# A change to a kernel

A Trainium2 kernel in raw Bass. Each change is traced through the code before it is run; then its result is given, and at the end why.

## The inputs

The reference program's inputs, by name, type and shape:

~~~text
L0_attn_X: float32 [2, 1024, 128]
L0_attn_W_qkv: float32 [128, 3072]
L0_attn_W_out: float32 [1024, 128]
L0_ffn_norm_weight: float32 [128]
L0_ffn_router_w: float32 [8, 128]
L0_ffn_sw1: float32 [128, 512]
L0_ffn_sb1: float32 [512]
L0_ffn_sw2: float32 [512, 128]
L0_ffn_sb2: float32 [128]
L0_ffn_ew1: float32 [8, 128, 512]
L0_ffn_eb1: float32 [8, 512]
L0_ffn_ew2: float32 [8, 512, 128]
L0_ffn_eb2: float32 [8, 128]
L1_attn_Wq: float32 [2048, 128]
L1_attn_Wk: float32 [2048, 128]
L1_attn_Wv: float32 [2048, 128]
L1_attn_Wo: float32 [128, 2048]
L1_attn_lambda_q1: float32 [8, 128]
L1_attn_lambda_k1: float32 [8, 128]
L1_attn_lambda_q2: float32 [8, 128]
L1_attn_lambda_k2: float32 [8, 128]
L1_attn_rms_scale: float32 [256]
L1_ffn_w1_w: float32 [512, 128]
L1_ffn_w1_s: float32 [512]
L1_ffn_w2_w: float32 [512, 128]
L1_ffn_w2_s: float32 [512]
L1_ffn_h1_w: float32 [512, 512]
L1_ffn_h1_s: float32 [512]
L1_ffn_h2_w: float32 [512, 512]
L1_ffn_h2_s: float32 [512]
L1_ffn_w3_w: float32 [128, 512]
L1_ffn_w3_s: float32 [128]
~~~

## The kernel

This version passes the check below. Parts that the changes do not touch are left out, as marked.

~~~python
import math
from contextlib import ExitStack
import concourse.bass as bass
from concourse import mybir
F32 = mybir.dt.float32
F32R = mybir.dt.float32r
ALU = mybir.AluOpType
ACT = mybir.ActivationFunctionType
AX = mybir.AxisListType
P = 128
EPS_LN = 1e-5
EPS_RMS0 = 1e-8
# ... lines 13 to 16 left out
def sandwich_kernel(nc, t, out):
    B, SEQ, D = t["x"].shape
    TOK = B * SEQ
    NT = TOK // P
    NC = TOK // BANK
    TPC = BANK // P
    KT = SEQ // P
    H0, DH0 = t["l0_wv"].shape[0], 64
# ... lines 25 to 28 left out
    HID = t["ffn0_w1"].shape[2]
    HT = HID // P
    SLOTS = B * KT
    assert D == P and B == 2 and KT == 8 and SEQ == 2 * BANK and HT == 4
    ctx = ExitStack()
    with ctx:
        def sem(name):
            return ctx.enter_context(nc.semaphore(name))
        def sb_in(scope):
            used = [0]
            def buffer(name, shape, dt=F32):
# ... lines 40 to 49 left out
                return scope.enter_context(nc.sbuf_tensor(name, shape, dt))
# ... lines 51 to 56 left out
        ps_s = ctx.enter_context(nc.psum_tensor("ps_s", [P, 2, 2, BANK], F32))
        ps_t = ctx.enter_context(nc.psum_tensor("ps_t", [P, 2, BANK], F32))
        ps_o = ctx.enter_context(nc.psum_tensor("ps_o", [P, BANK], F32))
        ps_m = ctx.enter_context(nc.psum_tensor("ps_m", [P, BANK], F32))
        sb = sb_in(ctx)
        X = sb("X", [P, NT, D])
# ... lines 63 to 67 left out
        mv = sb("mv", [P, 4, TPC, 2])
        rstd = sb("rstd", [P, 4, TPC])
        xhat = sb("xhat", [P, TPC, D])
# ... lines 71 to 76 stand in the diff
        sb = sb_in(scope)
        a0_wqk_raw = sb("a0_wqk_raw", [P, 2 * DH0])
        a0_wqk_hi = sb("a0_wqk_hi", [P, 2 * DH0], F32R)
# ... lines 80 to 97 left out
        a0_sum = sb("a0_sum", [P, 4])
        a0_rsum = sb("a0_rsum", [P, 4])
# ... lines 100 to 102 left out
        sb = sb_in(scope)
# ... lines 104 to 128 left out
        sb = sb_in(scope)
        WC = 4 * DH1 + DV1
        PAIR = 2 * P
# ... lines 132 to 172 left out
        sb = sb_in(scope)
# ... lines 174 to 180 left out
        assert f1_w.shape[1] <= 4 * SEQ + 2 * KT * D
        scope.close()
        f1_w12 = f1_w[:, 0:2 * HID].rearrange("p (w n) -> p w n", w=2)
        f1_wh = f1_w[:, 2 * HID:2 * HID + 2 * HT * HID].rearrange("p (w k n) -> p w k n", w=2, k=HT)
        f1_w3 = f1_w[:, 2 * HID + 2 * HT * HID:].rearrange("p (k n) -> p k n", k=HT)
        x_dram = t["x"].rearrange("b (t p) d -> p (b t) d", p=P)
# ... lines 187 to 193 stand in the diff
            "a0_q_copied", "a0_kh_copied", "a0_kl_copied", "a0_wq_scaled", "a0_wv_hi", "a0_wv_lo",
            "f0_comb_ready", "f0_combT_in", "f0_combT_ready", "f0_small_loaded", "f0_bias_in", "f0_nT_ready",
            "f0_logits", "f0_exped", "f0_w1_hi_ready", "f0_shared", "f0_w1_lo_ready", "f0_w2_first_loaded",
# ... lines 197 to 199 left out
            "a1_wv_hi", "a1_wv_split", "a1_wo_scaled", "a1_xh_ready", "a1_xk_ready", "a1_q_in", "a1_q_hi", "a1_q_lo",
# ... lines 201 to 208 left out
        def from0(count):
            return max(count, 0) if isinstance(count, int) else count
# ... lines 211 to 219 left out
        class Count:
            def __init__(self):
                self.base, self.n = 0, 0
            def next(self):
                self.n += 1
                return self.base + self.n
# ... lines 226 to 231 left out
        dve_steps = Count()
# ... lines 233 to 235 left out
        NORM_F0 = NORM_A0 + 2 * NC
        NORM_A1 = NORM_F0 + 2 * NC
        NORM_F1 = NORM_A1 + 2 * NC
        def norm_stats(dve, n, par, src):
            for i in range(TPC):
                ins = dve.bn_stats(stats[:, par, i, :], src(i))
            ins.then_inc(S["dve_step"], 1)
            dve.wait_ge(S["dve_step"], dve_steps.next())
            dve.sem_inc(S["waited"], 1)
            for i in range(TPC):
                ins = dve.bn_aggr(mv[:, par, i, :], stats[:, par, i, :])
            ins.then_inc(S["norm_var"], 1)
        def norm_apply(dve, n, par, src, dst):
            dve.wait_ge(S["norm_rstd"], n + 1)
            for i in range(TPC):
                ins = dve.tensor_scalar(dst(i), src(i), mv[:, par, i, 0:1], rstd[:, par, i:i + 1],
                                        ALU.subtract, ALU.mult)
            return ins
        def pool_rsqrt(pool, dst, src, eps):
            pool.tensor_scalar(dst, src, eps, None, ALU.add).then_inc(S["pool_step"], 1)
            pool.wait_ge(S["pool_step"], pool_steps.next())
            pool.sem_inc(S["waited"], 1)
            return pool.tensor_tensor(dst, dst, minus_half[:, 0:dst.shape[-1]], ALU.pow)
        def norm_rstd(pool, n, par):
            pool.wait_ge(S["norm_var"], n + 1)
            pool.sem_inc(S["waited"], 1)
            pool_rsqrt(pool, rstd[:, par, :], mv[:, par, :, 1], EPS_LN).then_inc(S["norm_rstd"], 1)
        def norm_rstd_rms(pool, n, par):
            pool.wait_ge(S["norm_var"], n + 1)
            pool.sem_inc(S["waited"], 1)
            pool.tensor_scalar(rstd[:, par, :], mv[:, par, :, 1], 1 + EPS_RMS0, EPS_LN * EPS_RMS0, ALU.mult, ALU.add)\
                .then_inc(S["pool_step"], 1)
            pool.wait_ge(S["pool_step"], pool_steps.next())
            pool.sem_inc(S["waited"], 1)
            pool.tensor_tensor(rstd[:, par, :], rstd[:, par, :], minus_half[:, 0:TPC], ALU.pow)\
                .then_inc(S["norm_rstd"], 1)
        def add_and_norm(dve, n, c, src, dst):
            norm_stats(dve, n, 0, src)
            norm_apply(dve, n, 0, src, lambda i: tile(xhat, i)).then_inc(S["dve_step"], 1)
            dve.wait_ge(S["dve_step"], dve_steps.next())
            dve.sem_inc(S["waited"], 1)
            xc = X[:, bass.ds(c * TPC, TPC), :]
            dve.tensor_tensor(xc, xc, xhat[:, :, :], ALU.add).then_inc(S["dve_step"], 1)
            dve.wait_ge(S["dve_step"], dve_steps.next())
            dve.sem_inc(S["waited"], 1)
            x_tile = lambda i: X[:, bass.ds(c * TPC + i, 1), :]
            norm_stats(dve, n + 1, 1, x_tile)
            return norm_apply(dve, n + 1, 1, x_tile, dst)
        def norm_pair(dve, stage, n, c, src):
            for i in range(2):
                par = c + i
                x_tile = lambda k: tile(X, (c + i) * TPC + k)
# ... lines 288 to 291 left out
                elif stage == 1:
                    norm_apply(dve, n + i, par, from_tile, staged).then_inc(S["dve_step"], 1)
                    dve_steps.next()
                elif stage == 2:
                    if i == 0:
                        dve.wait_ge(S["dve_step"], dve_steps.base + dve_steps.n)
                    xc = X[:, (c + i) * TPC:(c + i + 1) * TPC, :]
                    dve.tensor_tensor(xc, xc, xst[i][:, :, :], ALU.add).then_inc(S["dve_step"], 1)
                    dve_steps.next()
                elif stage == 3:
                    if i == 0:
                        dve.wait_ge(S["dve_step"], dve_steps.base + dve_steps.n)
                    norm_stats(dve, n + 2 + i, par, x_tile)
                else:
                    norm_apply(dve, n + 2 + i, par, x_tile, staged).then_inc(S["xst_ready"], 1)
        def tile(buf, i):
            return buf[:, bass.ds(i, 1), :]
# ... lines 309 to 311 left out
        def turn_pe(pe, k, c, src, bank=None):
            bank = ps_t[:, c % 2, :] if bank is None else bank
            pe.wait_ge(S["x_lo"], from0(k - 1))
# ... lines 315 to 322 left out
        def turn_dve(dve, k, c, src):
            dve.wait_ge(S["x_hi"], k + 1)
            cols = slice(c * BANK, (c + 1) * BANK)
            dve.tensor_tensor(xT_lo[:, cols], src, xT_hi[:, cols], ALU.subtract).then_inc(S["x_lo"], 1)
# ... lines 327 to 334 left out
        def input_dve(dve):
            dve.memset(ones[:, :], 1.0)
            dve.memset(Y[:, :, :], 0.0).then_inc(S["y_zero"], 1)
# ... lines 338 to 342 left out
            for c in range(NC):
                dve.wait_ge(S["x_turned"], from0(c - 1))
                norm_apply(dve, NORM_IN + c, c, lambda i: tile(X, c * TPC + i), lambda i: tile(xst[c % 2], i))\
                    .then_inc(S["xst_ready"], 1)
                if c < 2:
                    x_stats(c + 2)
                else:
                    turn_dve(dve, TURN_IN + c - 2, c - 2, ps_t[:, c % 2, :])
# ... lines 351 to 356 stand in the diff
            pool.memset(ident[:, :], 0.0).then_inc(S["ident_ready"], 1)
            pool.wait_ge(S["ident_ready"], 1)
            pool.affine_select(out=ident[:, :], in_=ident[:, :], compare_op=ALU.not_equal, fill=1.0, base=0,
                               pattern=[[-1, P]], channel_multiplier=1).then_inc(S["ident_ready"], 1)
            pool.wait_ge(S["ident_ready"], 2)
            pool.sem_inc(S["waited"], 1)
            pool.tensor_scalar(ident_r[:, :], ident[:, :], 1.0, 0.0, ALU.mult, ALU.add).then_inc(S["ident_ready"], 1)
            for c in range(NC):
                norm_rstd(pool, NORM_IN + c, c)
        def input_sp(sp):
            for c in range(NC):
                sp.dma_start(X[:, c * TPC:(c + 1) * TPC, :], x_dram[:, c * TPC:(c + 1) * TPC, :])\
                    .then_inc(S["x_loaded"][c], 16)
# ... lines 370 to 380 stand in the diff
        def a0_piece(j, s, first, last):
            piece = A0_PIECES[j].get(s)
            if piece is None or (first and piece[0] == "out" and j == 0) or (last and j == 1 and s in A0_NEXT):
                return None
            return piece
        def a0_splits(p, j, s, last):
# ... lines 387 to 401 stand in the diff
            def pair(p, first, last):
                for j in range(2):
                    body(p, j, p * 2 + j, first and j == 0, last and j == 1)
            heads(eng, H0 // 2, pair)
        def first_bank(i):
            return ps_s[:, i % 4 // 2, i % 2, :]
        def a0_pe_split(pe, piece, ps_m=ps_m):
            kind, b, half = piece
            if kind == "v":
                for i in range(TPC):
                    x = slice(b * SEQ + half * BANK + i * P, b * SEQ + half * BANK + (i + 1) * P)
                    dst = ps_m[:, i * P:(i + 1) * P]
# ... lines 414 to 422 left out
        def a0_pe_out(pe, p, block):
            pe.wait_ge(S["a0_o_out"], p * 8 + (4 + block + 1))
            for i in range(TPC):
                queries = slice(i * P, (i + 1) * P)
                pe.matmul(ps_m[:, queries], a0_o[block][:, queries], a0_wo[0][:, :], start=True, stop=False)
                ins = pe.matmul(ps_m[:, queries], a0_o2[block % 2][:, queries], a0_wo[1][:, :], start=False, stop=True)
            ins.then_inc(S["a0_out_in"], 1)
        def a0_pe_turn(pe, g, q):
            pe.wait_ge(S["a0_p_normed"], g + 1)
            for half in range(2):
                pe.wait_ge(S["a0_pt_lo"], from0(2 * g + (half - 1)))
                for j in range(4):
                    k0 = (half * 4 + j) * P
                    ins = pe.transpose(ps_t[:, half, j * P:(j + 1) * P].bitcast(F32R), a0_pr[q % 4][:, k0:k0 + P],
                                       ident_r[:, :])
                ins.then_inc(S["a0_turned"], 1)
        def a0_pe_pv(pe, n, j, of_head, quarter):
            if quarter == 0:
                pe.wait_ge(S["a0_pt_lo"], 8 * n + 8)
                pe.wait_ge(S["a0_o_out"], n)
            b, par = of_head // 2, of_head % 2
            for kt in range(2 * quarter, 2 * quarter + 2):
                pe.matmul(ps_o[:, :], a0_v[b][:, kt, j, :], a0_pth[par][:, kt, :], start=kt == 0, stop=False)
                ins = pe.matmul(ps_o[:, :], a0_v[b][:, kt, j, :], a0_ptl[par][:, kt, :], start=False, stop=kt == KT - 1)
            if quarter == 3:
                ins.then_inc(S["a0_pv"], 1)
        def a0_pe(pe):
# ... lines 450 to 453 left out
            def body(p, j, h, first, last):
                for s in range(SLOTS):
# ... lines 456 to 460 left out
                    pe.wait_ge(S["a0_exped"], from0(g - 1))
# ... lines 462 to 468 left out
                    if piece is not None:
                        a0_bank_free(pe, p, j, s, first, last)
                        if piece[0] == "out":
                            if piece[1] == 0:
                                pe.wait_ge(S["a0_wo_loaded"], p * 32 + 32)
                            a0_pe_out(pe, p + (j - 1), piece[1])
                        else:
                            if piece[0] == "v" and s == 2:
                                pe.wait_ge(S["a0_wv_lo"], p + 1)
# ... lines 478 to 495 stand in the diff
                    pe.wait_ge(S["a0_out_added"], 2 * H0 - 2)
                    a0_pe_out(pe, H0 // 2 - 1, 2)
            f0_pe_turn(pe, 0)
            pe.wait_ge(S["a0_out_added"], 2 * H0 - 1)
            a0_pe_out(pe, H0 // 2 - 1, 3)
        def a0_act_split(act, count, piece, ps_m=ps_m):
            kind, b, half = piece
            cols = slice(half * BANK, (half + 1) * BANK)
            act.wait_ge(S["a0_split_in"], count)
            if kind == "v":
                src = ps_m[:, :].rearrange("p (t j c) -> p t j c", j=2, c=DH0)
# ... lines 507 to 510 left out
        def a0_dve_split(dve, count, piece, ps_m=ps_m):
# ... lines 512 to 514 left out
            if kind == "v":
                src = ps_m[:, :].rearrange("p (t j c) -> p t j c", j=2, c=DH0)
# ... lines 517 to 523 left out
        def a0_act(act):
            for i, s in enumerate(A0_NEXT):
                a0_act_split(act, i + 1, A0_PIECES[0][s], first_bank(i))
            def pt_hi(g, q):
                for half in range(2):
                    act.wait_ge(S["a0_turned"], 2 * g + (half + 1))
                    act.activation(a0_pth[(q // 4) % 2][a0_pt_part(q, half)],
                                   ps_t[:, half, :].rearrange("p (t c) -> p t c", c=P), ACT.Copy)\
                        .then_inc(S["a0_pt_hi"], 1)
            def o_out(p, j, block):
                act.wait_ge(S["a0_pv"], p * 8 + (4 * j + block + 1))
                act.wait_ge(S["a0_out_in"], from0(p * 4 + (block - 1 if j else block - 3)))
                dst = a0_o2[block % 2] if j else a0_o[block]
                act.activation(dst[:, :], ps_o[:, :], ACT.Copy).then_inc(S["a0_o_out"], 1)
# ... lines 538 to 545 stand in the diff
                            o_out(p + (j - 1), 1 - j, block + 4)
# ... lines 547 to 565 stand in the diff
            o_out(H0 // 2 - 1, 1, 3)
        def a0_dve(dve):
            for i, s in enumerate(A0_NEXT):
                a0_dve_split(dve, i + 1, A0_PIECES[0][s], first_bank(i))
            def pt_lo(g, q):
                for half in range(2):
                    dve.wait_ge(S["a0_pt_hi"], 2 * g + (half + 1))
                    at = a0_pt_part(q, half)
                    dve.tensor_tensor(a0_ptl[(q // 4) % 2][at], ps_t[:, half, :].rearrange("p (t c) -> p t c", c=P),
                                      a0_pth[(q // 4) % 2][at], ALU.subtract).then_inc(S["a0_pt_lo"], 1)
            def add_out(n, of_head):
                dve.wait_ge(S["a0_out_in"], n + 1)
# ... lines 578 to 614 stand in the diff
            f0_dve_turn(dve, 0)
            add_out(n - 1, 3)
        def a0_pool(pool):
            def weights(h):
                pool.wait_ge(S["a0_wqk_loaded"], h * 16 + 16)
                pool.sem_inc(S["waited"], 1)
                wq = a0_wqk_raw[:, 0:DH0]
                pool.tensor_scalar(wq, wq, DH0 ** -0.5, 0.0, ALU.mult, ALU.add).then_inc(S["a0_wq_scaled"], 1)
                pool.wait_ge(S["a0_wq_scaled"], h + 1)
                pool.sem_inc(S["waited"], 1)
# ... lines 625 to 629 left out
            def value_weights(p):
                pool.wait_ge(S["a0_wv_loaded"], p * 32 + 32)
                pool.sem_inc(S["waited"], 1)
                pool.tensor_scalar(a0_wv_hi[:, :], a0_wv_raw[:, :], 1.0, 0.0, ALU.mult, ALU.add)\
                    .then_inc(S["a0_wv_hi"], 1)
                pool.wait_ge(S["a0_wv_hi"], p + 1)
                pool.tensor_tensor(a0_wv_lo[:, :], a0_wv_raw[:, :], a0_wv_hi[:, :], ALU.subtract)\
                    .then_inc(S["a0_wv_lo"], 1)
# ... lines 638 to 643 stand in the diff
                                   ALU.mult, ALU.mult).then_inc(S["a0_p_normed"], 1)
            def body(p, j, h, first, last):
                for s in range(SLOTS):
# ... lines 647 to 669 left out
        def a0_place_qk(sp, m, split, piece):
# ... lines 671 to 677 left out
            sp.sem_inc(S["waited"], 1)
# ... lines 679 to 706 left out
        def y0_norm(dve, stage, c):
            n = norm_a0(c, stage >= 3)
            x_tile = lambda k: tile(X, c * TPC + k)
            y_tile = lambda k: tile(Y, c * TPC + k)
            staged = lambda k: tile(xst[c % 2], k)
            xc = X[:, c * TPC:(c + 1) * TPC, :]
            if stage == 0:
                norm_stats(dve, n, c, y_tile)
            elif stage == 1:
                dve.wait_ge(S["x_turned"], TURN_A0 + max(c - 1, 0))
                norm_apply(dve, n, c, y_tile, staged).then_inc(S["dve_step"], 1)
                dve_steps.next()
            elif stage == 2:
                dve.wait_ge(S["dve_step"], dve_steps.base + dve_steps.n)
                dve.tensor_tensor(xc, xc, xst[c % 2][:, :, :], ALU.add).then_inc(S["dve_step"], 1)
                dve_steps.next()
            elif stage == 3:
                dve.wait_ge(S["dve_step"], dve_steps.base + dve_steps.n)
                norm_stats(dve, n, c, x_tile)
            else:
                norm_apply(dve, n, c, x_tile, staged).then_inc(S["xst_ready"], 1)
# ... lines 728 to 746 left out
        def f0_act_w1_hi(act, pos):
            e = f0_expert(pos)
            act.wait_ge(S["f0_w1_loaded"][e], 16)
            act.activation(f0_w1_hi[:, pos, :], f0_w1_raw[:, e, :], ACT.Copy).then_inc(S["f0_w1_hi_ready"], 1)
# ... lines 751 to 919 left out
        def f0_dve(dve):
# ... lines 921 to 924 left out
            dve.sem_inc(S["waited"], 1)
# ... lines 926 to 929 left out
            def add_bias(c):
                dve.wait_ge(S["f0_bias_in"], c + 1)
                dve.wait_ge(S["f0_shared"], c + 1)
                dve.sem_inc(S["waited"], 1)
                y = Y[:, bass.ds(c * TPC, TPC), :].rearrange("p t d -> p (t d)")
                dve.tensor_tensor(y, ps_o[:, :], y, ALU.add).then_inc(S["f0_added"], 1)
# ... lines 936 to 945 left out
            def add_experts(c):
# ... lines 947 to 950 left out
                dve.sem_inc(S["waited"], 1)
            y_of = lambda c: lambda i: Y[:, bass.ds(c * TPC + i, 1), :]
            add_bias(0)
            for pos in range(1, NE):
                add_expert(0, pos)
                if pos < 5:
                    for stage in ((0,), (1, 2), (3,), (4,))[pos - 1]:
                        for c in (2, 3):
                            if stage == 0 and c == 2:
                                dve.wait_ge(S["a0_out_added"], 2 * H0)
# ... lines 961 to 966 left out
            dve.sem_inc(S["waited"], 1)
            add_and_norm(dve, NORM_F0, 0, y_of(0), y_of(0)).then_inc(S["x1_ready"], 1)
            with dve.Fori(1, NC - 1) as c:
                dve_steps.enter(c - 1, 4)
                add_experts(c)
                add_and_norm(dve, c * 2 + NORM_F0, c, y_of(c), y_of(c)).then_inc(S["x1_ready"], 1)
# ... lines 973 to 980 left out
            dve.sem_inc(S["waited"], 1)
        def f0_pool(pool):
# ... lines 983 to 987 left out
            pool.wait_ge(S["a0_turned"], 2 * H0 * SLOTS)
# ... lines 989 to 997 left out
            for c in range(NC - 1):
                norm_rstd(pool, c * 2 + NORM_F0, 0)
                norm_rstd(pool, c * 2 + (NORM_F0 + 1), 1)
                a1_keys(pool, c)
        WT_SLOT, WV_SLOT, AM_SLOT, M_SLOT, Q_SLOT, WO_SLOT = 7, 8, 9, 5, 10, 8
# ... lines 1003 to 1019 stand in the diff
        def a1_tile_of(s, lag):
            return (s - lag) % SLOTS
        def a1_pe_wt(pe, h, which, dst):
            pe.wait_ge(S["a1_w_loaded"], 16 * h + 16)
            for j in ((0, 1, 2, 3), (4, 5))[which]:
                k = j % 4
                ins = pe.transpose(dst[:, k * P:(k + 1) * P], a1_w_raw[:, j * P:(j + 1) * P], ident[:, :])
# ... lines 1027 to 1038 left out
        def a1_pe_q(pe, piece, dst):
# ... lines 1040 to 1044 left out
            pe.matmul(dst, a1_am_lo[:, w], xT_hi[:, x], start=False, stop=True).then_inc(S["a1_q_in"], 1)
        def a1_act_q(act, count, piece, src):
            b, m, half = piece
            act.wait_ge(S["a1_q_in"], count)
            act.activation(a1_q[b][m][:, 0, half * BANK:(half + 1) * BANK], src, ACT.Copy).then_inc(S["a1_q_hi"], 1)
        def a1_dve_q(dve, count, piece, src):
            b, m, half = piece
            cols = slice(half * BANK, (half + 1) * BANK)
            dve.wait_ge(S["a1_q_hi"], count)
            dve.tensor_tensor(a1_q[b][m][:, 1, cols], src, a1_q[b][m][:, 0, cols], ALU.subtract)\
                .then_inc(S["a1_q_lo"], 1)
# ... lines 1056 to 1061 left out
        def a1_act_am(act, h, src):
            act.wait_ge(S["a1_am_in"], h + 1)
            act.activation(a1_am_hi[:, :], src[:, 0:2 * P], ACT.Copy, scale=DH1 ** -0.5).then_inc(S["a1_am_hi"], 1)
        def a1_dve_am(dve, h, src):
            dve.wait_ge(S["a1_am_hi"], h + 1)
            dve.scalar_tensor_tensor(out=a1_am_lo[:, :], in0=src[:, 0:2 * P], scalar=DH1 ** -0.5, in1=a1_am_hi[:, :],
                                     op0=ALU.mult, op1=ALU.subtract).then_inc(S["a1_am_lo"], 1)
        def a1_act_m(act, h, src):
            act.wait_ge(S["a1_m_in"], h + 1)
            act.activation(a1_mw_hi[:, 0:D], src[:, 0:D], ACT.Copy).then_inc(S["a1_m_hi"], 1)
        def a1_dve_m(dve, h, src):
            dve.wait_ge(S["a1_m_hi"], h + 1)
            dve.tensor_tensor(a1_mw_lo[:, 0:D], src[:, 0:D], a1_mw_hi[:, 0:D], ALU.subtract).then_inc(S["a1_m_lo"], 1)
        def a1_wo_scale(pool, h):
# ... lines 1076 to 1078 left out
            pool.sem_inc(S["waited"], 1)
# ... lines 1080 to 1083 left out
        def a1_pe_turn(pe, c, bank):
            pe.wait_ge(S["x1_ready"], c + 1)
# ... lines 1086 to 1091 left out
        def a1_pe_prepare(pe, pos):
            if pos in A1_TURNS:
                if pos == NE - 1:
                    pe.wait_ge(S["a1_q_lo"], NQ)
# ... lines 1096 to 1106 left out
            elif pos in A1_QUERIES:
# ... lines 1108 to 1110 left out
                else:
                    pe.wait_ge(S["a1_q_lo"], 2)
# ... lines 1113 to 1129 left out
        def a1_dve_prepare(dve, pos):
            def step(ins):
                ins.then_inc(S["dve_step"], 1)
                dve.wait_ge(S["dve_step"], dve_steps.next())
# ... lines 1134 to 1146 left out
            elif pos + 1 in A1_QUERIES:
                for i in A1_QUERIES[pos + 1]:
                    a1_dve_q(dve, i + 1, (0, *Q_PIECES[i]), (ps_m, ps_o)[i % 2][:, :])
        def a1_keys(pool, c):
            pool.wait_ge(S["x1_ready"], c + 1)
            b, tiles = c * TPC // KT, slice(c * TPC % KT, c * TPC % KT + TPC)
            y = Y[:, c * TPC:(c + 1) * TPC, :]
            pool.tensor_scalar(a1_xh[b][:, tiles, :], y, 1.0, 0.0, ALU.mult, ALU.add).then_inc(S["a1_xh_ready"], 1)
# ... lines 1155 to 1177 stand in the diff
                b, q = s // KT, s % KT
                pe.wait_ge(S["a1_exped"], from0(2 * g + (m - 1)))
                qs = slice(q * P, (q + 1) * P)
                for half in range(2):
                    k = slice(b * SEQ + half * BANK, b * SEQ + (half + 1) * BANK)
                    dst = ps_s[:, m, half, :]
                    pe.matmul(dst, a1_q[b][m][:, 0, qs], xT_hi[:, k], start=True, stop=False)
                    pe.matmul(dst, a1_q[b][m][:, 0, qs], xT_lo[:, k], start=False, stop=False)
# ... lines 1186 to 1195 stand in the diff
                    return
# ... lines 1197 to 1203 stand in the diff
                if s == M_SLOT:
                    a1_pe_m(pe, h, spare)
                elif s == WT_SLOT:
                    a1_pe_wt(pe, h + 1, 0, spare)
                elif s == WV_SLOT:
                    a1_pe_wt(pe, h + 1, 1, spare)
                elif s == AM_SLOT:
                    a1_pe_am(pe, h + 1, spare)
                else:
# ... lines 1213 to 1225 stand in the diff
                    return
                elif s == WT_SLOT:
                    pe.wait_ge(S["a1_wt_out"], 2 * h + 3)
                elif s == WV_SLOT:
                    pe.wait_ge(S["a1_wt_out"], 2 * h + 4)
                elif s == AM_SLOT:
                    pe.wait_ge(S["a1_am_lo"], h + 2)
            def turn_p(h, s, first, last):
                g = h * SLOTS + (s - LAG_TURN)
                src = a1_pr[a1_tile_of(s, LAG_TURN) % 4][0]
                pe.wait_ge(S["a1_combined"], g + 1)
                for half in range(2):
                    pe.wait_ge(S["a1_pt_lo"], from0(2 * g + (half - 1)))
# ... lines 1239 to 1245 left out
            def weigh(h, s):
# ... lines 1247 to 1251 left out
                if not odd:
                    pe.wait_ge(S["a1_z_lo"], from0(group))
                pe.wait_ge(S["a1_pt_lo"], 4 * group + (3 + odd))
                for kt in range(4 * odd, 4 * odd + 4):
                    dst = ps_o[:, 0:PAIR]
# ... lines 1257 to 1261 left out
            def project(h, s):
# ... lines 1263 to 1270 left out
                pe.wait_ge(S["a1_added"], from0(g))
                dst = ps_m[:, 0:D + DV1]
                pe.matmul(dst, a1_zh[:, zs], a1_mw_hi[:, :], start=True, stop=False)
                pe.matmul(dst, a1_zh[:, zs], a1_mw_lo[:, :], start=False, stop=False)
                pe.matmul(dst, a1_zl[:, zs], a1_mw_hi[:, :], start=False, stop=True).then_inc(S["a1_zp"], 1)
            def slot(h, s, first, last):
# ... lines 1277 to 1280 left out
                if live:
                    if s == 0:
                        pe.wait_ge(S["a1_q_lo"], h * (2 * NQ) + NQ)
                    elif s == KT:
                        pe.wait_ge(S["a1_q_lo"], h * (2 * NQ) + 2 * NQ)
# ... lines 1286 to 1297 left out
        def a1_act(act):
            spare = ps_t[:, 1, :]
            def softmax(g, s, m):
                act.wait_ge(S["a1_negmaxed"], 2 * g + (m + 1))
                act.wait_ge(S["a1_turned"], from0(2 * (g - 3)))
# ... lines 1303 to 1313 stand in the diff
                    return
                elif s == WT_SLOT:
                    a1_act_wt(act, h + 1, 0, spare)
                elif s == WV_SLOT:
                    a1_act_wt(act, h + 1, 1, spare)
                elif s == AM_SLOT:
                    a1_act_am(act, h + 1, spare)
            def at_hi(h, s):
                t = a1_tile_of(s, LAG_TURN)
                g = h * SLOTS + (s - LAG_TURN)
                act.wait_ge(S["a1_pv"], from0(h * (SLOTS // 2) + ((s - LAG_TURN) // 2 - 1)))
# ... lines 1325 to 1329 left out
            def z_hi(h, s):
                group = h * (SLOTS // 2) + (s - LAG_PV) // 2
                act.wait_ge(S["a1_pv"], group + 1)
                act.wait_ge(S["a1_zp"], from0(2 * group))
# ... lines 1334 to 1340 left out
            def slot(h, s, first, last):
# ... lines 1342 to 1350 left out
                if a1_lag(s, LAG_TURN, first):
# ... lines 1352 to 1354 left out
            def body(h, first, last):
                for s in range(TAIL if last else SLOTS):
                    slot(h, s, first, last)
# ... lines 1358 to 1364 stand in the diff
                    .then_inc(S["a1_negmaxed"], 1)
            def factors(h, s):
                t = a1_tile_of(s, 1)
# ... lines 1368 to 1371 left out
                dve.reciprocal(a1_rsum[:, i, :], a1_sum[:, i, :]).then_inc(S["a1_rsummed"], 1)
                dve.wait_ge(S["a1_rsummed"], g + 1)
                dve.sem_inc(S["waited"], 1)
                dve.scalar_tensor_tensor(out=a1_c[:, i:i + 1], in0=a1_rsum[:, i, 1:2],
# ... lines 1376 to 1386 stand in the diff
                    a1_dve_am(dve, h + 1, spare)
            def at_lo(h, s):
                t = a1_tile_of(s, LAG_TURN)
                g = h * SLOTS + (s - LAG_TURN)
                for half in range(2):
                    dve.wait_ge(S["a1_pt_hi"], 2 * g + (half + 1))
                    at = (slice(None), slice(half * 4, half * 4 + 4), slice(t % 2 * P, (t % 2 + 1) * P))
                    dve.tensor_tensor(a1_atl[t // 2 % 2][at], ps_t[:, half, :].rearrange("p (t c) -> p t c", c=P),
                                      a1_ath[t // 2 % 2][at], ALU.subtract).then_inc(S["a1_pt_lo"], 1)
            def z_lo(h, s):
                group = h * (SLOTS // 2) + (s - LAG_PV) // 2
                dve.wait_ge(S["a1_z_hi"], group + 1)
                dve.tensor_tensor(a1_zl[:, :], ps_o[:, 0:PAIR], a1_zh[:, :], ALU.subtract).then_inc(S["a1_z_lo"], 1)
            def add_out(h, s):
                t = a1_tile_of(s, LAG_Z)
                g = h * SLOTS + (s - LAG_Z)
                dve.wait_ge(S["a1_rms_ready"], g + 1)
                y = Y[:, t, :]
                dve.scalar_tensor_tensor(out=y, in0=ps_m[:, 0:D], scalar=a1_r[:, t % 2:t % 2 + 1], in1=y,
                                         op0=ALU.mult, op1=ALU.add).then_inc(S["a1_added"], 1)
            def slot(h, s, first, last):
                live = s < SLOTS
                g = h * SLOTS + s
                if a1_lag(s, 1, first):
# ... lines 1411 to 1419 stand in the diff
                if a1_lag(s, LAG_Z, first):
                    add_out(h, s)
# ... lines 1422 to 1425 left out
                if a1_lag(s, LAG_TURN, first):
                    at_lo(h, s)
                if last and SLOTS - 2 <= s < SLOTS + 3:
                    if s == SLOTS - 2:
                        dve.wait_ge(S["a1_added"], h * SLOTS + KT)
# ... lines 1431 to 1435 left out
        def a1_pool(pool):
            def scale_p2(h, s):
# ... lines 1438 to 1440 left out
                pool.sem_inc(S["waited"], 1)
                p2 = a1_p[a1_tile_of(s, 1) % 4][1][:, :]
                pool.tensor_scalar(p2, p2, a1_c[:, i:i + 1], 1.0, ALU.mult, ALU.mult).then_inc(S["a1_p2_scaled"], 1)
            def combine(h, s):
# ... lines 1445 to 1447 left out
                pool.tensor_tensor(p1, p1, p2, ALU.add).then_inc(S["a1_combined"], 1)
            def rms(h, s):
# ... lines 1450 to 1453 left out
                pool.wait_ge(S["a1_added"], from0(g - 1))
                pool.sem_inc(S["waited"], 1)
# ... lines 1456 to 1458 left out
                pool.tensor_tensor(r, r, minus_half[:, 0:1], ALU.pow).then_inc(S["a1_rms_power"], 1)
                pool.wait_ge(S["a1_rms_power"], g + 1)
                pool.tensor_tensor(r, r, a1_rsum[:, t % RING, 0:1], ALU.mult).then_inc(S["a1_rms_ready"], 1)
            def split_wv(h, first):
# ... lines 1463 to 1465 left out
                pool.sem_inc(S["waited"], 1)
                wv = a1_w_raw[:, 4 * DH1:4 * DH1 + DV1]
                pool.tensor_scalar(a1_mw_hi[:, D:D + DV1], wv, 1.0, 0.0, ALU.mult, ALU.add).then_inc(S["a1_wv_hi"], 1)
                pool.wait_ge(S["a1_wv_hi"], h + 1)
                pool.tensor_tensor(a1_mw_lo[:, D:D + DV1], wv, a1_mw_hi[:, D:D + DV1], ALU.subtract)\
                    .then_inc(S["a1_wv_split"], 1)
            def slot(h, s, first, last):
                if a1_lag(s, LAG_Z, first):
                    rms(h, s)
                if s == M_SLOT:
                    split_wv(h, first)
# ... lines 1477 to 1485 stand in the diff
                    pool.wait_ge(S["a1_xk_ready"], NC)
                    pool.memset(Y[:, :, :], 0.0).then_inc(S["y_zero"], 1)
# ... lines 1488 to 1490 left out
                if last and s in (SLOTS - 2, SLOTS + 1):
                    for i in range(2):
                        norm_rstd(pool, NORM_A1 + (0 if s == SLOTS - 2 else 2) + i, i)
# ... lines 1494 to 1517 left out
        def f1_weights(pool, part):
            n = f1_w.shape[1] // 6 + 1
            ws = slice(part * n, min((part + 1) * n, f1_w.shape[1]))
            if part == 0:
                pool.wait_ge(S["f1_loaded"], 32)
                pool.wait_ge(S["a1_pv"], (H1 - 1) * SLOTS // 2 + KT // 2)
            pool.tensor_scalar(f1_w[:, ws], f1_raw[:, ws], 1.0, 0.0, ALU.mult, ALU.add).then_inc(S["f1_w_ready"], 1)
# ... lines 1525 to 1630 left out
        def f1_dve(dve):
# ... lines 1632 to 1640 left out
            def low(p, item):
                stage, i, kt = item // (2 * HT), item // HT % 2, item % HT
# ... lines 1643 to 1648 left out
            def body(p, first):
# ... lines 1650 to 1673 left out
                for i in range(2):
                    dve.wait_ge(S["f1_y_used"], 2 * p + i + 1)
                    xc = X[:, (2 * p + i) * TPC:(2 * p + i + 1) * TPC, :]
                    dve.tensor_tensor(xc, xc, xst[i][:, :, :], ALU.add).then_inc(S["x_final"], 1)
# ... lines 1678 to 1701 left out
        block = ctx.enter_context(nc.Block())
# ... lines 1703 to 1738 left out
def kernel(**inputs):
# ... lines 1740 to 1744 left out
    D, H0, DH0, H1, HID, E = 128, 16, 64, 8, 512, 8
# ... lines 1746 to 1755 left out
    col = lambda a: a.reshape(-1, D).T
# ... lines 1757 to 1782 left out
~~~

## The check

Each version is built for the chip and then run in the instruction-level simulator with its race detector on. The run must end, and the outputs must be finite and agree with the reference within bounds. A version can fail by a data race, a semaphore race, a deadlock, NaN or inf, wrong values, a read of memory that it has not written, or a refusal by the build. The simulator fills memory that was never written with NaN and refuses most reads of bytes that still belong to an earlier tile.

## Change 1, to the kernel above

~~~diff
--- before.py
+++ after.py
@@ -71,6 +71,7 @@
         xst = [sb(f"xst{i}", [P, TPC, D]) for i in range(2)]
         ones = sb("ones", [P, P])
         minus_half = sb("minus_half", [P, TPC])
+        minus_one = sb("minus_one", [P, 1])
         Y = sb("Y", [P, NT, D])
         Yflat = Y[:, :, :].rearrange("p t d -> p (t d)")
         scope = ExitStack()
@@ -187,7 +188,7 @@
         out_dram = out.rearrange("b (t p) d -> p (b t) d", p=P)
         S = {name: ctx.enter_context(nc.semaphore(name)) for name in (
             "pool_step", "norm_var", "norm_rstd", "waited", "x_lo", "x_turned", "x_hi", "ident_ready", "xst_ready",
-            "y_zero", "x1_ready", "dve_step", "out_stored", "x_final",
+            "y_zero", "x1_ready", "x1_applied", "x1_summed", "dve_step", "out_stored", "x_final",
             "a0_out_added", "a0_split_lo", "a0_split_in", "a0_o_out", "a0_out_in", "a0_p_normed", "a0_pt_lo",
             "a0_turned", "a0_pv", "a0_w_lo", "a0_wv_loaded", "a0_exped", "a0_scores", "a0_wo_loaded",
             "a0_split_hi", "a0_pt_hi", "a0_negmaxed", "a0_rsummed", "a0_wqk_loaded", "a0_w_hi",
@@ -351,6 +352,7 @@
             for c in range(2, NC):
                 turn_dve(dve, TURN_IN + c, c, ps_t[:, c % 2, :])
         def input_pool(pool):
+            pool.memset(minus_one[:, :], -1.0)
             pool.memset(minus_half[:, :], -0.5).then_inc(S["pool_step"], 1)
             pool.wait_ge(S["pool_step"], pool_steps.next())
             pool.sem_inc(S["waited"], 1)
@@ -370,11 +372,12 @@
                 if c == 0:
                     a0_load_first(sp)
         A0_PIECES = (
-            {0: ("qk", 1, 0), 2: ("v", 0, 0), 3: ("out", 2), 4: ("qk", 1, 1), 5: ("v", 0, 1), 7: ("out", 3),
-             8: ("v", 1, 0), 10: ("qk", 0, 0), 12: ("qk", 0, 1), 13: ("v", 1, 1)},
-            {0: ("qk", 1, 0), 4: ("qk", 1, 1), 10: ("qk", 0, 0), 11: ("out", 0), 12: ("qk", 0, 1), 15: ("out", 1)})
+            {0: ("out", 1), 1: ("qk", 1, 0), 2: ("v", 0, 0), 3: ("qk", 1, 1), 4: ("out", 2), 5: ("v", 0, 1), 8: ("out", 3),
+             9: ("v", 1, 0), 10: ("qk", 0, 0), 12: ("qk", 0, 1), 13: ("v", 1, 1)},
+            {1: ("qk", 1, 0), 3: ("qk", 1, 1), 10: ("qk", 0, 0), 12: ("qk", 0, 1), 13: ("out", 0)})
         A0_NEXT = (10, 12)
-        A0_QK = (0, 4, 10, 12)
+        A0_QK = (1, 3, 10, 12)
+        A0_LAG_TURN, A0_LAG_PV = 3, 7
         UPPER, LOWER = slice(0, DH0), slice(DH0, 2 * DH0)
         A0_SPLITS = [[s for s in pieces if pieces[s][0] != "out"] for pieces in A0_PIECES]
         A0_PAIR_SPLITS = len(A0_SPLITS[0]) + len(A0_SPLITS[1])
@@ -387,15 +390,13 @@
             n = sum(1 for z in A0_SPLITS[j] if z <= s and not (last and j == 1 and z in A0_NEXT))
             return p * A0_PAIR_SPLITS + (len(A0_NEXT) + j * len(A0_SPLITS[0]) + n)
         def a0_outs(p, j, s):
-            return p * 4 + (2 * j - 2 + sum(1 for z in A0_PIECES[j] if z <= s and A0_PIECES[j][z][0] == "out"))
+            return p * 4 + (3 * j - 3 + sum(1 for z in A0_PIECES[j] if z <= s and A0_PIECES[j][z][0] == "out"))
         def a0_bank_free(pe, p, j, s, first, last):
             z = s - 1
             while z >= 0 and a0_piece(j, z, first, last) is None:
                 z -= 1
             if z >= 0 and A0_PIECES[j][z][0] == "out":
                 pe.wait_ge(S["a0_out_added"], a0_outs(p, j, z))
-            elif z < 0 and j == 0 and not first:
-                pe.wait_ge(S["a0_out_added"], p * 4 - 2)
             else:
                 pe.wait_ge(S["a0_split_lo"], a0_splits(p, j, z, last))
         def a0_pairs(eng, body):
@@ -478,18 +479,21 @@
                             if s == A0_NEXT[0]:
                                 pe.wait_ge(S["a0_w_lo"], h + 2)
                             a0_pe_split(pe, piece)
-                    if not (first and s < 2):
-                        a0_pe_turn(pe, g - 2, (s - 2) % SLOTS)
-                    n, quarter = (s - 6) // 4, (s - 6) % 4
+                    if not (first and s < A0_LAG_TURN):
+                        a0_pe_turn(pe, g - A0_LAG_TURN, (s - A0_LAG_TURN) % SLOTS)
+                    n, quarter = (s - A0_LAG_PV) // 4, (s - A0_LAG_PV) % 4
                     if not (first and n < 0):
-                        if s in (6, 14):
+                        if s in (A0_LAG_PV, A0_LAG_PV + KT):
                             pe.wait_ge(S["a0_split_lo"], a0_splits(p, j, s - 1, last))
                         a0_pe_pv(pe, h * 4 + n, j if n >= 0 else 1 - j, n % 4, quarter)
             a0_pairs(pe, body)
             g, n = H0 * SLOTS, H0 * 4
-            for i in range(2):
-                a0_pe_turn(pe, g - 2 + i, SLOTS - 2 + i)
-                a0_pe_pv(pe, n - 2, 1, 2, 2 + i)
+            for i in range(3):
+                a0_pe_turn(pe, g - 3 + i, SLOTS - 3 + i)
+                a0_pe_pv(pe, n - 2, 1, 2, 1 + i)
+                if i == 0:
+                    pe.wait_ge(S["a0_out_added"], 2 * H0 - 3)
+                    a0_pe_out(pe, H0 // 2 - 1, 1)
             for quarter in range(4):
                 a0_pe_pv(pe, n - 1, 1, 3, quarter)
                 if quarter == 1:
@@ -538,8 +542,8 @@
             def body(p, j, h, first, last):
                 for s in range(SLOTS):
                     g = h * SLOTS + s
-                    if s % 4 == 2 and not (first and s < 10):
-                        block = (s - 10) // 4
+                    if s % 4 == 3 and not (first and s < A0_LAG_PV + 4):
+                        block = (s - (A0_LAG_PV + 4)) // 4
                         if block >= 0:
                             o_out(p, j, block)
                         else:
@@ -547,19 +551,20 @@
                     piece = a0_piece(j, s, first, last)
                     if piece is not None and piece[0] != "out":
                         a0_act_split(act, a0_splits(p, j, s, last), piece)
-                    if not (first and s < 2):
-                        q = (s - 2) % SLOTS
+                    if not (first and s < A0_LAG_TURN):
+                        q = (s - A0_LAG_TURN) % SLOTS
                         if q % 4 == 0:
-                            act.wait_ge(S["a0_pv"], from0(h * 4 + ((s - 2) // 4 - 1)))
-                        pt_hi(g - 2, q)
+                            act.wait_ge(S["a0_pv"], from0(h * 4 + ((s - A0_LAG_TURN) // 4 - 1)))
+                        pt_hi(g - A0_LAG_TURN, q)
                     act.wait_ge(S["a0_negmaxed"], g + 1)
                     act.wait_ge(S["a0_turned"], from0(2 * g - 6))
                     act.activation(a0_p[s % 4][:, :], ps_s[:, s % 2, :, :], ACT.Exp, bias=a0_negmax[:, s % 4:s % 4 + 1],
                                    accum_out=a0_sum[:, s % 4:s % 4 + 1]).then_inc(S["a0_exped"], 1)
             a0_pairs(act, body)
             g = H0 * SLOTS
+            pt_hi(g - 3, SLOTS - 3)
+            f0_act_w1_hi(act, 0)
             pt_hi(g - 2, SLOTS - 2)
-            f0_act_w1_hi(act, 0)
             pt_hi(g - 1, SLOTS - 1)
             o_out(H0 // 2 - 1, 1, 2)
             f0_act_turn(act, 0)
@@ -578,37 +583,31 @@
                 dve.wait_ge(S["a0_out_added"], n)
                 y = Yflat[:, of_head * BANK:(of_head + 1) * BANK]
                 dve.tensor_tensor(y, ps_m[:, :], y, ALU.add).then_inc(S["a0_out_added"], 1)
-            def rsum(g, s):
-                col = slice(s % 4, s % 4 + 1)
-                dve.wait_ge(S["a0_exped"], g + 1)
-                dve.wait_ge(S["a0_p_normed"], from0(g - 3))
-                dve.reciprocal(a0_rsum[:, col], a0_sum[:, col]).then_inc(S["a0_rsummed"], 1)
             def body(p, j, h, first, last):
                 for s in range(SLOTS):
                     g = h * SLOTS + s
                     dve.wait_ge(S["a0_scores"], g + 1)
                     dve.tensor_reduce(a0_negmax[:, s % 4:s % 4 + 1], ps_s[:, s % 2, :, :], AX.XY, ALU.max, negate=True)\
                         .then_inc(S["a0_negmaxed"], 1)
-                    if not (first and s < 1):
-                        rsum(g - 1, (s - 1) % SLOTS)
                     piece = a0_piece(j, s, first, last)
                     if piece is not None and piece[0] == "out":
                         add_out((p + (j - 1)) * 4 + piece[1], piece[1])
                     elif piece is not None:
                         a0_dve_split(dve, a0_splits(p, j, s, last), piece)
-                    if not (first and s < 2):
-                        pt_lo(g - 2, (s - 2) % SLOTS)
+                    if not (first and s < A0_LAG_TURN):
+                        pt_lo(g - A0_LAG_TURN, (s - A0_LAG_TURN) % SLOTS)
                     if last and s >= SLOTS - 3:
                         if s == SLOTS - 3:
                             dve.wait_ge(S["a0_out_added"], 2 * H0 - 3)
                         y0_norm(dve, s - (SLOTS - 3), 0)
             a0_pairs(dve, body)
             g, n = H0 * SLOTS, 2 * H0
-            rsum(g - 1, SLOTS - 1)
+            pt_lo(g - 3, SLOTS - 3)
+            y0_norm(dve, 3, 0)
+            add_out(n - 3, 1)
             pt_lo(g - 2, SLOTS - 2)
-            y0_norm(dve, 3, 0)
+            y0_norm(dve, 4, 0)
             pt_lo(g - 1, SLOTS - 1)
-            y0_norm(dve, 4, 0)
             add_out(n - 2, 2)
             dve.wait_ge(S["a0_out_added"], n - 2)
             y0_norm(dve, 0, 1)
@@ -638,6 +637,11 @@
             weights(0)
             value_weights(0)
             def scale(g, s):
+                col = slice(s % 4, s % 4 + 1)
+                pool.wait_ge(S["a0_exped"], g + 1)
+                pool.sem_inc(S["waited"], 1)
+                pool.tensor_tensor(a0_rsum[:, col], a0_sum[:, col], minus_one[:, :], ALU.pow)\
+                    .then_inc(S["a0_rsummed"], 1)
                 pool.wait_ge(S["a0_rsummed"], g + 1)
                 pool.sem_inc(S["waited"], 1)
                 pool.tensor_scalar(a0_p[s % 4][:, :], a0_p[s % 4][:, :], a0_rsum[:, s % 4:s % 4 + 1], 1.0,
@@ -1003,17 +1007,17 @@
         LAG_TURN, LAG_PV, LAG_Z = 2, 4, 6
         TAIL = SLOTS + LAG_Z
         Q_PIECES = [(m, half) for half in range(2) for m in range(2)]
-        Q_SECOND = (0, 1, 4, 6)
-        X_SLOT = 2
+        Q_SECOND = ((0, 1, 2, 3), (0, 1, 4, 6))
+        X_SLOT = 3
         NQ = len(Q_PIECES)
-        def a1_q_piece(s, last):
-            if s in Q_SECOND:
-                return 1, *Q_PIECES[Q_SECOND.index(s)]
+        def a1_q_piece(s, first, last):
+            if s in Q_SECOND[first]:
+                return 1, *Q_PIECES[Q_SECOND[first].index(s)]
             if Q_SLOT <= s < Q_SLOT + NQ and not last:
                 return 0, *Q_PIECES[s - Q_SLOT]
             return None
-        def a1_q_done(h, s):
-            n = sum(1 for z in Q_SECOND if z <= s) + min(max(s + 1 - Q_SLOT, 0), NQ)
+        def a1_q_done(h, s, first):
+            n = sum(1 for z in Q_SECOND[first] if z <= s) + min(max(s + 1 - Q_SLOT, 0), NQ)
             return h * (2 * NQ) + (NQ + n)
         def a1_lag(s, lag, first):
             return (s >= lag or not first) and s - lag < SLOTS
@@ -1155,23 +1159,24 @@
             pool.wait_ge(S["a1_xh_ready"], c + 1)
             pool.tensor_tensor(a1_xl[b][:, tiles, :], y, a1_xh[b][:, tiles, :], ALU.subtract)\
                 .then_inc(S["a1_xk_ready"], 1)
-        def x1_norm(dve, stage):
-            c, n = NC - 1, NORM_F0 + 2 * (NC - 1)
-            x_tile = lambda i: tile(X, c * TPC + i)
-            y_tile = lambda i: tile(Y, c * TPC + i)
-            xc = X[:, c * TPC:(c + 1) * TPC, :]
-            if stage == 0:
-                norm_stats(dve, n, 0, y_tile)
-            elif stage == 1:
-                norm_apply(dve, n, 0, y_tile, lambda i: tile(xhat, i)).then_inc(S["dve_step"], 1)
-                dve.wait_ge(S["dve_step"], dve_steps.next())
-            elif stage == 2:
-                dve.tensor_tensor(xc, xc, xhat[:, :, :], ALU.add).then_inc(S["dve_step"], 1)
-                dve.wait_ge(S["dve_step"], dve_steps.next())
-            elif stage == 3:
-                norm_stats(dve, n + 1, 1, x_tile)
-            else:
-                norm_apply(dve, n + 1, 1, x_tile, y_tile).then_inc(S["x1_ready"], 1)
+        X1_CHUNK, X1_NORM = NC - 1, NORM_F0 + 2 * (NC - 1)
+        def x1_stats(dve, i):
+            if i:
+                dve.wait_ge(S["x1_summed"], 1)
+            norm_stats(dve, X1_NORM + i, i, lambda k: tile((Y, X)[i], X1_CHUNK * TPC + k))
+        def x1_apply(pool, i):
+            norm_rstd(pool, X1_NORM + i, i)
+            pool.wait_ge(S["norm_rstd"], X1_NORM + i + 1)
+            pool.sem_inc(S["waited"], 1)
+            for k in range(TPC):
+                t = X1_CHUNK * TPC + k
+                dst, src = (tile(xhat, k), tile(Y, t)) if i == 0 else (tile(Y, t), tile(X, t))
+                ins = pool.tensor_scalar(dst, src, mv[:, i, k, 0:1], rstd[:, i, k:k + 1], ALU.subtract, ALU.mult)
+            ins.then_inc(S["x1_applied" if i == 0 else "x1_ready"], 1)
+            if i == 0:
+                pool.wait_ge(S["x1_applied"], 1)
+                xc = X[:, X1_CHUNK * TPC:(X1_CHUNK + 1) * TPC, :]
+                pool.tensor_tensor(xc, xc, xhat[:, :, :], ALU.add).then_inc(S["x1_summed"], 1)
         def a1_pe(pe):
             spare = ps_t[:, 1, :]
             def scores(g, s, m):
@@ -1186,10 +1191,10 @@
                     ins = pe.matmul(dst, a1_q[b][m][:, 1, qs], xT_hi[:, k], start=False, stop=True)
                 ins.then_inc(S["a1_scores"], 1)
             def spare_work(h, s, first, last):
-                piece = a1_q_piece(s, last)
+                piece = a1_q_piece(s, first, last)
                 prep = not last and s in (WT_SLOT, WV_SLOT, AM_SLOT)
                 if first and s == X_SLOT:
-                    pe.wait_ge(S["a1_q_lo"], a1_q_done(h, s - 1))
+                    pe.wait_ge(S["a1_q_lo"], a1_q_done(h, s - 1, first))
                     a1_pe_turn(pe, NC - 1, spare)
                     return
                 if piece is None and not prep and s != M_SLOT:
@@ -1197,7 +1202,7 @@
                 if first and s == 0:
                     pe.wait_ge(S["f0_added"], NC * NE)
                     pe.wait_ge(S["x_lo"], TURN_F0 + NC - 1)
-                if first and s == Q_SECOND[2]:
+                if first and s == Q_SECOND[True][2]:
                     pe.wait_ge(S["x_lo"], TURN_F0 + NC)
                 if not (first and s < 3):
                     pe.wait_ge(S["a1_pt_lo"], 2 * (h * SLOTS + s - 2))
@@ -1213,13 +1218,13 @@
                     if s == Q_SLOT:
                         pe.wait_ge(S["a1_am_lo"], h + 2)
                     if s > 0:
-                        pe.wait_ge(S["a1_q_lo"], a1_q_done(h, s - 1))
+                        pe.wait_ge(S["a1_q_lo"], a1_q_done(h, s - 1, first))
                     a1_pe_q(pe, piece, spare)
             def spare_done(h, s, first, last):
                 if first and s == X_SLOT:
                     pe.wait_ge(S["x_lo"], TURN_F0 + NC)
-                elif a1_q_piece(s, last) is not None:
-                    pe.wait_ge(S["a1_q_lo"], a1_q_done(h, s))
+                elif a1_q_piece(s, first, last) is not None:
+                    pe.wait_ge(S["a1_q_lo"], a1_q_done(h, s, first))
                 elif s == M_SLOT:
                     pe.wait_ge(S["a1_m_lo"], h + 1)
                 elif last:
@@ -1303,11 +1308,11 @@
                 act.activation(a1_p[s % 4][m][:, :], ps_s[:, m, :, :], ACT.Exp, bias=a1_negmax[:, s % 2, m:m + 1],
                                accum_out=a1_sum[:, s % RING, m:m + 1]).then_inc(S["a1_exped"], 1)
             def spare_out(h, s, first, last):
-                piece = a1_q_piece(s, last)
+                piece = a1_q_piece(s, first, last)
                 if first and s == X_SLOT:
                     turn_act(act, TURN_F0 + NC - 1, NC - 1, 1.0, spare)
                 elif piece is not None:
-                    a1_act_q(act, a1_q_done(h, s), piece, spare)
+                    a1_act_q(act, a1_q_done(h, s, first), piece, spare)
                 elif s == M_SLOT:
                     a1_act_m(act, h, spare)
                 elif last:
@@ -1358,7 +1363,7 @@
             heads(act, H1, body)
         def a1_dve(dve):
             spare = ps_t[:, 1, :]
-            x1_norm(dve, 0)
+            x1_stats(dve, 0)
             def negmax(g, s, m):
                 dve.wait_ge(S["a1_scores"], 2 * g + (m + 1))
                 dve.tensor_reduce(a1_negmax[:, s % 2, m:m + 1], ps_s[:, m, :, :], AX.XY, ALU.max, negate=True)\
@@ -1376,11 +1381,11 @@
                                          scalar=a1_sum[:, i, 0:1], in1=a1_neglam[:, bass.ds(head, 1)],
                                          op0=ALU.mult, op1=ALU.mult).then_inc(S["a1_c_ready"], 1)
             def spare_lo(h, s, first, last):
-                piece = a1_q_piece(s, last)
+                piece = a1_q_piece(s, first, last)
                 if first and s == X_SLOT:
                     turn_dve(dve, TURN_F0 + NC - 1, NC - 1, spare)
                 elif piece is not None:
-                    a1_dve_q(dve, a1_q_done(h, s), piece, spare)
+                    a1_dve_q(dve, a1_q_done(h, s, first), piece, spare)
                 elif s == M_SLOT:
                     a1_dve_m(dve, h, spare)
                 elif s == AM_SLOT and not last:
@@ -1411,9 +1416,8 @@
                     factors(h, s)
                 if live:
                     negmax(g, s, 0)
-                    if first and s < 2:
-                        for stage in ((1, 2, 3), (4,))[s]:
-                            x1_norm(dve, stage)
+                    if first and s == 1:
+                        x1_stats(dve, 1)
                     spare_lo(h, s, first, last)
                 if first and s == LAG_Z:
                     dve.wait_ge(S["y_zero"], 2)
@@ -1477,9 +1481,8 @@
                 if a1_lag(s, 1, first):
                     scale_p2(h, s)
                     combine(h, s)
-                if first and s == 0:
-                    for i in range(2):
-                        norm_rstd(pool, NORM_F0 + 2 * (NC - 1) + i, i)
+                if first and s < 2:
+                    x1_apply(pool, s)
                 if first and s == X_SLOT:
                     a1_keys(pool, NC - 1)
                     pool.wait_ge(S["x_turned"], TURN_F0 + NC)
~~~

### Trace

1. Hunks in order.
 - `minus_one` [P,1] in SBUF. New semaphores `x1_applied`, `x1_summed`.
 - `input_pool` memsets `minus_one`.
 - `A0_PIECES` and `A0_QK` rescheduled on bank `ps_m`. `A0_LAG_TURN` = 3, `A0_LAG_PV` = 7.
 - `a0_outs` offset changes, and one branch of `a0_bank_free` goes.
 - `a0_pe`, `a0_act`, `a0_dve`: lags and tails change; `rsum` leaves VectorE.
 - `scale` on GpSimd computes `a0_rsum` by `pow`.
 - `Q_SECOND` becomes a pair of tuples, and `X_SLOT` goes from 2 to 3.
 - `x1_norm` is split into `x1_stats` (VectorE) and `x1_apply` (GpSimd), touching X, Y, `xhat`, `mv`, `rstd`.
 - `a1_q_piece` and `a1_q_done` take `first` at their call sites.

2. `minus_one`: its memset precedes that of `minus_half`, which increments `pool_step`, and the pool waits on that before any `scale`. Operands are SBUF fp32 [P,1] on both inputs and the output. `ALU.pow` with exponent -1 gives the reciprocal of a positive sum. This closes.

3. Removed `rsum` carried waits on `a0_exped` and `a0_p_normed`. Is `a0_sum[s%4]` overwritten too early? Exp g waits `a0_turned` >= 2g-6, so tile g-4 is turned. That turn waited `a0_p_normed` >= g-3, which follows the pool's read of the sum. `a0_negmax` of g is rewritten after `a0_scores` g+1, itself after `a0_exped` >= g-1, so exp g-4 is finished. Both close.

4. `a0_outs`: before pair p the outs number 4(p-1)+1 = 4p-3. At j=0, s=0 the formula gives 4p-3+1 = 4p-2, correct. At j=1, s=13 it gives 4p+1, correct. For p=0, j=1 it gives 1, and the j=0 outs are skipped when `first`.

5. Does out 1 at j=0, s=0 overwrite `ps_m` before out 0 (previous head, s=13) is added? The branch waiting on `a0_out_added` is gone, and the remaining wait is on splits. PE at s=0 has passed `a0_exped` >= g-1, so exp of slot 14 is done, and it waited for negmax of slot 14. VectorE issued that after `add_out` in slot 13, and the Trainium skill's page on TensorE calls VectorE strict FIFO. This closes.

6. PV: blocks run at s=7..10, 11..14, 15..2, 3..6. `o_out` runs at 11, 15, 3, 7. At s=7 block 0 needs `a0_pt_lo` >= 8, with tiles 0..3 turned in slots 3..6. The `a0_pth` wait at s=7 is `a0_pv` >= 4h, whose last block ended at s=6. Value pieces 2 and 5 precede 7; pieces 9 and 13 precede 15, after the old v[1] use ended at s=6. Out 2 at s=4 follows `o_out` at 3, and out 3 at s=8 follows 7.

7. Tail: after turn g-3 PE waits `a0_out_added` >= 29, met by slot 13's add. Turn g-1 needs `a0_pt_lo` up to 510, and `pt_lo(g-2)` supplies 2*255 = 510 before `y0_norm(4)`. The chain does not cycle. The placement of `f0_w1_hi` in memory is left out, so its earlier write cannot be checked.

8. `x1_apply(0)`: waits `norm_var`, makes `rstd`, waits `norm_rstd`, writes `xhat`, waits `x1_applied`, adds into X and increments `x1_summed`. VectorE's slot 1 waits `x1_summed` >= 1, then increments `norm_var` for the pool's slot 1. In slot 1 the pool first needs `a1_c_ready` from `factors`, which VectorE issues before `x1_stats(1)`. No cycle. Earlier `xhat` and `rstd` readers on VectorE precede the `norm_var` increment. The fourth `x1_ready` increment, now from the pool, follows VectorE's third through `norm_var`.

9. `Q_SECOND[first]`: True selects (0,1,4,6), False selects (0,1,2,3). For head 0 `a1_q_done(0, 2, True)` = 4+2 = 6. Later heads finish the second-half queries at s=3, before s=8 needs them.

10. `X_SLOT` = 3. The spare bank is `spare = ps_t[:, 1, :]`. The tile transposes use both halves of `ps_t`: VectorE's `at_lo` reads `ps_t[:, half, :]`. With `LAG_TURN` = 2, slot 2 of head 0 turns tile 0 into `ps_t[:,0]` and `ps_t[:,1]`. Is the bank free when slot 3 writes the X turn into it?

11. The general guard is `if not (first and s < 3): pe.wait_ge(S["a1_pt_lo"], 2 * (h * SLOTS + s - 2))`, which at s=3 would demand 2. The X branch stands above it: it waits `a1_q_lo` >= 6, calls `a1_pe_turn(pe, NC - 1, spare)` and does `return`. At s=2 no tile had been turned, as the value 2*(s-2) = 0 also shows. At s=3 the guard is needed and is bypassed.

12. Does another wait imply `a1_pt_lo` >= 2?
 - `a1_q_lo` = 6 is reached by VectorE in slot 1 (pieces at 0 and 1), before `at_lo` of slot 2.
 - `x1_ready` >= 4 comes from the pool's slot 1, which needs VectorE's slot 1 only.
 - Scores of g=3 wait `a1_exped` >= 5 or 6, which needs the two negmaxes of tile 2. The first is printed before `at_lo`. The place of the second is in left-out lines; the printed `negmax(g, s, 0)` is what m=0 needs.
 - The guard's own formula counts tiles turned in earlier slots, so spare work runs before the slot's `turn_p`. That one waits for 1 and then 2 too late to help.
 - Inner lines of `a1_pe_turn` are left out; the helper `turn_pe` has a wait on `x_lo` k-1, which belongs to earlier X turns.

13. So VectorE's read of `ps_t[:,1]` for tile 0 (half 1) and TensorE's transposes of X chunk 3 into the same bank are unordered. The skill's page on PSUM says TensorE writing while VectorE reads one bank and quadrant is a collision, so semaphores must guard it. If the write wins, the low part of tile 0 would be wrong as well.

14. Forecast: the a0 reschedule and the pool's X1 path hold on the printed lines. The fault met first is the missing `a1_pt_lo` wait at slot 3 of head 0, a PSUM access pair that nothing printed orders. A race detector should report it before values are compared. The remaining doubt is the left-out lines of `a1_pe_turn` and of PE's `slot`.

Verdict before the run: it fails with a data race (chance of passing: 12 in 100).

### Result

The version failed with a data race.

~~~text
PsumBankConflict: PSUM bank conflict (core 0): PE WRITE(ps_t) and the earlier Activation READ(ps_t) both use PSUM bank 5, partitions 0-31, and nothing orders them: the earlier instruction is Activation instruction #1123 and engine PE is only synchronized with Activation instructions through #1121.
Prior Instruction I-12185 : ACT Activation wait:S[a1_turned]>=2 out=[dt.float32r@a1_ath0_set+1024:[[2048, 128], [256, 4], [1, 128]]] in=[dt.float32@ps_t_set+512:[[1024, 128], [1, 512]], 0, 1, 0] func=ActivationFunctionType.Copy  update:S[a1_pt_hi]++1
Current Instruction I-7527 :  PE Matmult wait:S[x_lo]>=10 out=[dt.float32@ps_t_set+512:[[1024, 128], [1, 128]]] in=[dt.float32@ident_set:[[128, 128], [1, 128]], dt.float32@Y_set+1536:[[2048, 128], [1, 128]]] start_tensor_calc=True stop_tensor_calc=True is_transpose=True tile_size=(128, 128) tile_position=(0, 0) 
~~~

## Trying a fix

Step 11 found it: the X branch at slot 3 bypasses the `a1_pt_lo` guard. The message's waiting transpose (`x_lo` >= 10) is that turn, into `ps_t_set+512`. Its ACT read (`a1_turned` >= 2) is `at_hi` of tile 0, half 1; step 13 named the VectorE read. Count needed: 2.

~~~diff
--- before.py
+++ after.py
@@ -1196,4 +1196,5 @@
                 if first and s == X_SLOT:
                     pe.wait_ge(S["a1_q_lo"], a1_q_done(h, s - 1, first))
+                    pe.wait_ge(S["a1_pt_lo"], 2 * (h * SLOTS + s - 2))
                     a1_pe_turn(pe, NC - 1, spare)
                     return
~~~

At slot 3 the wait asks for 2, both halves of tile 0. VectorE's second increment follows its read of half 1, and that read follows ACT's `a1_pt_hi`, so one wait orders both readers. Tile 0 is turned in slot 2, and its `at_lo` needs nothing from PE's slot 3, so no cycle is expected. The guard asks the same relative count at slot 4. Later heads' changed query slots keep their guard; a hidden second fault is the main doubt. Chance of passing: 88 in 100.

The patched version passed the check.

The run confirms the added wait in the simulator; the patched version was not run on a chip. It cures the fault: the turn now follows both engines' reads of tile 0, half 1. PE gives up starting this turn before `at_lo` has finished, and the rest of the change stays. That no cycle arises rested in part on left-out lines of the `slot` bodies of PE and VectorE; the run, which ended, bears it out. The printed lines show no second place to mend. No run tested the other hunks alone.

## Why change 1 failed

The rule is that of the message and of step 13: two engines may not touch one bank and quadrant unless something orders them.

In the kernel before the change the same early return was safe. `X_SLOT` was 2, spare work came before that slot's turn, and the guard's value there is 0.

A chip is exposed too: the PSUM page says such an overlap raises `PSUM_COLLISION` and returns wrong data to the reader. Chip behaviour here: not run.

The trace in hindsight. The forecast was right. Steps 10 to 12 decided it: the moved `X_SLOT`, the bypassed guard, and no other wait found that implies it. Step 13 followed VectorE's read, while the message names ScalarE's earlier read of the same half, which the same missing wait leaves open.

Step 12 left open the unprinted lines of `a1_pe_turn` and PE's `slot`, and the place of the second negmax. The message settles that nothing there ordered ScalarE's read before the turn. Step 8 rested on left-out lines for the pool's `a1_c_ready` wait, and step 7 left the memory of `f0_w1_hi` unchecked. The patched version passed the simulator with both unchanged.

To carry over. When scheduled work on a shared PSUM bank moves to a later slot, and its branch returns before the general guard, evaluate that guard at the new slot. If it asks for more than it did at the old slot, find an ordering, direct or through other waits passed before the work, that covers the bank's new readers, or add one.
